# A change to a kernel

A Trainium2 kernel in raw Bass. Each change is traced through the code before it is run; then its result is given, and at the end why.

## The inputs

From the reference program:

~~~python
kernel_name = 'mk_adaln_ffn_d1_seqx_r4_bf0c65'
~~~

The reference program's inputs, by name, type and shape:

~~~text
x: float32 [32, 64, 1024]
cond_128: float32 [32, 128]
fside_S_0: float32 [64]
L0_cond_weight: float32 [64, 16, 9]
L0_cond_c_weight: float32 [64, 128]
L0_ffn_A_w: float32 [512, 1024]
L0_ffn_B_w: float32 [1024, 512]
L0_ffn_Wq_w: float32 [16, 1024]
L0_ffn_keys: float32 [64, 16]
~~~

## The kernel

This version passes the check below. Parts that the changes do not touch are left out, as marked.

~~~python
from contextlib import ExitStack
import concourse.bass as bass
from concourse import mybir
ALU = mybir.AluOpType
ACT = mybir.ActivationFunctionType
F32 = mybir.dt.float32
F32R = mybir.dt.float32r
P = 128
TAKEN = -float(2**127)
SCALING = 2.0
NT = 16
TW = 5
TS = 4
FP = 6
NP = (NT - 2 - FP) // 2
TB = 3
LD = FP + 2 * NP
NN = 8
NG = 4
TG = NT // NG
NH = NN // 2
CI = 16
R = 8
LB = 128
NM = LB + 1
LK = LB // 2
L = 1024
J = 512
RD = 16
JQ = J + RD
HB = JQ // 2
E = 64
RANK = 8
JC = J // P
D = 128
SMALL_CW, SMALL_C, SMALL_B, SMALL_K, SMALL_KH, SMALL_M = 0, 64, 96, 100, 164, 228
SMALL = 229
def adaln_ffn(nc, x_blocks, x_rows, conv_w, a_wq, b_w, small, out):
    with ExitStack() as ctx:
        def sb(name, shape, dt=F32):
            return ctx.enter_context(nc.sbuf_tensor(name, shape, dt))
        def ps(name, shape):
            return ctx.enter_context(nc.psum_tensor(name, shape, F32))
        def sem(name):
            return ctx.enter_context(nc.semaphore(name))
        XB, XN = 3, 4
        XE, XO = NN * (LK + 1), NN * LK
        XS, XG = XE + XO, NH * NM
        XW = XS + XO
# ... lines 50 to 52 left out
        x_lo = sb("x_lo", [P, 2, 3 * XO], F32R)
        x_nat = sb("x_nat", [P, XN, L])
        b_raw = x_nat
        w_raw = sb("w_raw", [P, 2, 2, P])
# ... lines 57 to 68 left out
        b_hi = sb("b_hi", [P, JC, L], F32R)
        b_lo = sb("b_lo", [P, JC, L], F32R)
# ... lines 71 to 74 left out
        zt_hi = sb("zt_hi", [P, 7, 2, P], F32R)
        zt_lo = sb("zt_lo", [P, 7, 2, P], F32R)
# ... lines 77 to 103 left out
        z_dram = nc.dram_tensor("z_dram", (2, 4, 32, 4, P), F32, kind="Internal").ap()
# ... lines 105 to 190 left out
        s_nm = sem("s_nm")
        s_e = sem("s_e")
        s_dve = sem("s_dve")
        s_alone = sem("s_alone")
        s_zg = sem("s_zg")
        s_zt = sem("s_zt")
        s_zo = sem("s_zo")
        s_zi = sem("s_zi")
        s_zthi = sem("s_zthi")
        s_ztlo = sem("s_ztlo")
        s_out = sem("s_out")
        s_added = sem("s_added")
        block = ctx.enter_context(nc.Block())
        STEPS = 7
        A_DVE = (5, 7)
        A_POOL = 6
        A_ACT = tuple(r for r in range(R) if r not in A_DVE and r != A_POOL)
        def a_hi_done(r):
            if r == A_POOL:
                return s_ahp, 1
            return (s_ahd, A_DVE.index(r) + 1) if r in A_DVE else (s_ahi, A_ACT.index(r) + 1)
        def x_split_count(t, half=1):
            return 2 * t + half + 1 if t < 2 else t + 3
        BP = 4
        def w_lo_done(g):
            return (s_wlop, 1) if g == 1 else (s_wlo, max(g, 1))
        def b_lo_done(c):
            return (s_blo, c) if c else (s_blop, BP)
        def x_lo_done(t, half=1):
            return s_xlo, x_split_count(t, half)
        def x_come(t):
            if t >= TW:
                return s_xe[t % 2], 16 * ((t - TW) // 2 + 1)
            return s_xb[t % XB], 16 * (t // XB + (t % XB == 2))
        def x_slot(t):
            return x_blk[:, t % 2 * XW:(t % 2 + 1) * XW] if t >= TW else x_blk[:, t % XB * XS:(t % XB + 1) * XS]
        def w_src(g):
            return w_raw[:, g] if g < 2 else w_late[:, g - 2]
        def out_count(t, k):
            return 2 * (t if t < FP else t - 2 * NP) + k + 1
        def zt_first(t):
            return 4 * (t % 2)
        def zt_of(tile):
            return zt_raw[tile % 2].rearrange("j tb c tl -> j c tb tl")
        def zt_half(tile, half):
            return a_raw[:, tile % 2, 0:J].rearrange("j (tb x) -> j tb x", tb=4)[:, :, 64 * half:64 * half + 64]
        def zt_at(zt, first, count):
            return zt[:, first:first + count].rearrange("j b c (tb tl) -> j (b c) tb tl", tb=4)
        def sums_at(s):
            return z_sums[:, s].rearrange("j tb (c tl) -> j c tb tl", c=JC)
        def pair_banks(m):
            if m == NP - 1:
                return p_conv[:, 0, :], p_conv[:, 1, :], p_conv[:, 2, :], p_t[:]
            return p_out[:, 0, :], p_out[:, 1, :], p_conv[:, 2, :], p_t[:]
        def rows_come(t):
            return s_xn[t % XN], 16 * (t // XN + 1)
        def x_part(x, t, half):
            if t == 0:
                return x[:, half * XG:(half + 1) * XG]
            if t == 1:
                return x[:, XE:XS] if half else x[:, 0:XE]
            return x[:, 0:XS] if t < TW else x[:, 0:3 * XO]
        def x_raw(t, half):
            return x_part(x_slot(t) if t < TW else x_slot(t)[:, NN:], t, half)
        def rows_done(t, ab=1):
            if t == 0:
                return s_hc, ab + 1
            return (s_hc, t + 2) if t < TW else (s_conv, 2 * t + ab + 1)
        def conv_rows(t, half=1):
            if t == 0 and half:
                return p_conv[:, 2, :].rearrange("q (ab kn) -> q ab kn", ab=2)
            return p_out[:] if t == 1 else p_conv[:, 0:2, 0:256] if t == 0 else p_conv[:, 0:2, :]
        def z_bank(t, k):
            return (p_out if t == 1 else p_z)[:, k, :]
        def u_bank(pair):
            return p_z[:, 1 - pair, :]
        def scores_at(t):
            return z_bank(t, 0)[:, HB:HB + (2 if t >= TS else 1) * E]
        def parts(t):
            if t == NT - 1:
                return ((p_out[:, 0, :], 0, 512), (p_out[:, 1, 0:256], 512, 768), (p_z[:, 0, 0:256], 768, 1024))
            return ((p_out[:, 0, :], 0, 512), (p_out[:, 1, :], 512, 1024))
        @block.sync
        def _(sp):
            def load_blocks(t):
                if t >= TW:
                    last = max(t - 2, TW - 1)
                    sp.wait_ge(s_xhi, x_split_count(last))
                    sp.wait_ge(*x_lo_done(last))
                elif t >= XB:
                    sp.wait_ge(s_xhi, x_split_count(t - XB))
                    sp.wait_ge(*x_lo_done(t - XB))
                sp.dma_start(x_slot(t)[:, 0:XS], x_blocks[t]).then_inc(x_come(t)[0], 16)
            def load_rows(t):
                if t >= XN:
                    sp.wait_ge(s_st[t % XN], 32 * (t // XN))
                else:
                    sp.wait_ge(*b_lo_done(t))
                sp.dma_start(x_nat[:, t % XN, :], x_rows[t]).then_inc(s_xn[t % XN], 16)
            def store(t, k):
                _, lo, hi = parts(t)[k]
                sp.wait_ge(s_added, out_count(t, k))
                sp.dma_start(out[t][:, lo:hi], x_nat[:, t % XN, lo:hi]).then_inc(s_st[t % XN], 16)
            def store_half(m, row, col, s):
                t, cols = FP + 2 * m + row, slice(col * J, (col + 1) * J)
                sp.wait_ge(s, m + 1)
                sp.dma_start(out[t][:, cols], x_nat[:, t % XN, cols]).then_inc(s_st[t % XN], 16)
            def load_b(k, rows, half):
                sp.dma_start(b_sums[(0, 1, 2, 2)[k]], b_w[:, 2 * rows:2 * rows + 2, half * J:(half + 1) * J]).then_inc(s_bt[k], 16)
            sp.dma_start(w_raw[:, 0], conv_w[:, 0]).then_inc(s_w[0], 16)
            for h in range(2):
                sp.dma_start(x_part(x_slot(0), 0, h), x_part(x_blocks[0], 0, h)).then_inc(s_x0[h], 16)
            for h in range(2):
                sp.dma_start(x_part(x_slot(1), 1, h), x_part(x_blocks[1], 1, h)).then_inc(s_x1[h], 16)
# ... lines 305 to 309 left out
            sp.dma_start(w_raw[:, 1], conv_w[:, 1]).then_inc(s_w[1], 16)
            for c in range(JC):
                sp.dma_start(b_raw[:, c, :], b_w[:, c]).then_inc(s_b[c], 16)
            load_blocks(4)
            def z_out(t):
                sp.wait_ge(s_zt, t + 1)
                if t >= 2:
                    sp.wait_ge(s_zi, 16 * (t - 1))
                for tb in range(4):
                    sp.dma_start(z_dram[t % 2, :, :, tb, :].rearrange("q jl x -> jl q x"),
                                 z_t[32 * tb:32 * tb + 32].rearrange("p (q x) -> p q x", q=4)).then_inc(s_zo, 16)
            def z_in(t):
                sp.wait_ge(s_zo, 64 * (t + 1))
                if 2 <= t < FP + 2:
                    sp.wait_ge(s_ztlo, t - 1)
                elif t >= FP + 2:
                    m = (t - FP - 2) // 2
                    sp.wait_ge(s_zsum, 3 * m + 3)
                    sp.wait_ge(*((s_z22lo, m + 1) if t % 2 else (s_z1lo, m + 1)))
                sp.dma_start(zt_raw[t % 2].rearrange("p tb c tl -> p (tb c tl)"),
                             z_dram[t % 2].rearrange("q jl tb x -> (q jl) (tb x)")).then_inc(s_zi, 16)
# ... lines 331 to 388 left out
            for k in range(XN):
                last = NT - XN + k
                sp.wait_ge(s_st[k], 32 * (last // XN) + 16 * len(parts(last)))
        @block.gpsimd
        def _(pool):
# ... lines 394 to 405 left out
            def split_w(g):
                pool.wait_ge(s_whi, g + 1)
                nc.gpsimd.tensor_tensor(w_lo[:, g % 2], w_raw[:, g], w_hi[:, g % 2].bitcast(F32), ALU.subtract).then_inc(s_wlop, 1)
            def split_b(c, piece):
                cols = slice(piece * L // BP, (piece + 1) * L // BP)
                pool.wait_ge(s_bhi, c + 1)
                nc.gpsimd.tensor_tensor(b_lo[:, c, cols], b_raw[:, c, cols], b_hi[:, c, cols].bitcast(F32),
                                        ALU.subtract).then_inc(s_blop, 1)
# ... lines 414 to 417 left out
        def _(act):
            def high(dst, src, s):
                nc.scalar.activation(dst, src, ACT.Copy).then_inc(s, 1)
            def split_w(g):
                act.wait_ge(s_w[g], 16)
                if g >= 2:
                    act.wait_ge(s_conv, 2 * TG * (g - 1))
                high(w_hi[:, g % 2], w_src(g), s_whi)
            def split_x(t, half=1):
                if t < 2:
                    act.wait_ge((s_x0, s_x1)[t][half], 16)
                else:
                    act.wait_ge(*x_come(t))
                if t >= 2:
                    act.wait_ge(s_conv, 2 * (t - 1))
                if t >= TW:
                    act.wait_ge(s_xd, 2 * (t - TW + 1))
                high(x_part(x_hi[:, t % 2], t, half), x_raw(t, half), s_xhi)
            def sum_w(g):
                act.wait_ge(s_ws, g)
                if g >= 2:
                    act.wait_ge(s_conv, 2 * TG * (g - 1))
                high(ws_hi[:, g % 2], ws_raw[:], s_wshi)
# ... lines 441 to 454 left out
            def add_u_shared(t):
                act.wait_ge(s_cs, t - TW + 1)
                if t == 2 * TG:
                    act.wait_ge(s_u, 2)
                if t > TW:
                    act.wait_ge(s_tr, 2 * (t - 1) + 1)
                both = p_conv[:, 0:2, :].rearrange("q ab (k n) -> q ab k n", n=NN)
                for n in range(NN):
                    at = t % TG * NN + n
                    last = nc.scalar.activation(both[:, :, :, n], both[:, 1, :, n].unsqueeze(1).to_broadcast([P, 2, LK]),
                                                ACT.Identity, bias=u[:, t // TG, at:at + 1])
                last.then_inc(s_cu, 1)
            def split_h(t):
                act.wait_ge(s_tr, 2 * (t + 1))
                if t >= 2:
                    act.wait_ge(s_z, t - 1)
                high(h_hi[:, t % 2], h_t[:], s_hhi)
            def split_a(r):
                act.wait_ge(s_a[r], 16)
                high(a_hi[:, r, :], a_raw[:, r, :], s_ahi)
            def split_b(c):
                act.wait_ge(s_b[c], 16)
                high(b_hi[:, c, :], b_raw[:, c, :], s_bhi)
            def split_z(t):
                if t == LD:
                    act.wait_ge(s_p2, NP)
                elif t == LD + 1:
                    act.wait_ge(s_p3, NP)
                elif t >= 2:
                    act.wait_ge(s_out, out_count(t - 2, 1))
                act.wait_ge(s_zi, 16 * (t + 1))
                high(zt_at(zt_hi, zt_first(t), 2), zt_of(t), s_zthi)
            def split_z1(m):
                if m:
                    act.wait_ge(s_p2, m)
                else:
                    act.wait_ge(s_out, out_count(FP - 2, 1))
                act.wait_ge(s_zi, 16 * (FP + 2 * m + 1))
                high(zt_at(zt_hi, 0, 2), zt_of(FP + 2 * m), s_z1hi)
            def split_z12(m):
                if m:
                    act.wait_ge(s_p6, m)
                act.wait_ge(s_zsum, 3 * m + 2)
                high(zt_at(zt_hi, 2, 2), sums_at(1), s_z12hi)
            def split_z34(m):
                if m:
                    act.wait_ge(s_p3, m)
                else:
                    act.wait_ge(s_out, out_count(FP - 1, 1))
                act.wait_ge(s_zsum, 3 * m + 3)
                high(zt_at(zt_hi, 4, 2), sums_at(0), s_z34hi)
            def split_z22(m):
                if m:
                    act.wait_ge(s_p4, m)
                act.wait_ge(s_zi, 16 * (FP + 2 * m + 2))
                high(zt_at(zt_hi, 6, 1), zt_of(FP + 2 * m + 1)[:, 2:4], s_z22hi)
            def split_bt(k):
                act.wait_ge(s_btsum, (1, 3, 2, 4)[k])
                high(bt_hi[:, k], b_sums[(0, 0, 1, 0)[k]], s_bthi)
            def copy_xy(m):
                x, y, _, _ = pair_banks(m)
                act.wait_ge(s_p1, m + 1)
                if m == 0:
                    act.wait_ge(s_added, out_count(FP - 1, 1))
                elif m < NP - 1:
                    act.wait_ge(s_c12, m)
                high(y, x, s_xy)
            def copy_yz(m):
                _, y, _, z = pair_banks(m)
                act.wait_ge(s_p6, m + 1)
                if m:
                    act.wait_ge(s_c21, m)
                high(z, y, s_yz)
            def copy_zx(m):
                x, _, _, z = pair_banks(m)
                act.wait_ge(s_p7, m + 1)
                act.wait_ge(s_c11, m + 1)
                high(x, z, s_zx)
            def take_q(i):
                act.wait_ge(s_zq, i + 1)
                if i == 0:
                    act.wait_ge(s_qz, 1)
                if 1 <= i < TS:
                    act.wait_ge(s_qtp, i)
                if i > TS:
                    act.wait_ge(s_qd, i - TS)
                query = z_bank(i, 1)[:, J - HB:HB]
                if i < TS:
                    high(q_w[:, 0:RD], query, s_q)
                else:
                    high(q_s[:].rearrange("t (k d) -> t k d", k=2), query.unsqueeze(1).to_broadcast([P, 2, RD]), s_q)
            def copy_q(i):
                act.wait_ge(s_qtp, i + 1)
                high(q_f[:], p_conv[:, 2, 0:P], s_qt)
            def split_q(i):
                act.wait_ge(s_qd, i - TS + 1)
                high(q_hi[:], q_x[:], s_qhi)
            def spread_q(i):
                act.wait_ge(s_qlo, i - TS + 1)
                act.wait_ge(s_scp, i)
                if i == TS:
                    act.wait_ge(s_qtz, 1)
                for b in range(4):
                    block = slice(32 * b, 32 * b + 32)
                    last = nc.scalar.activation(q_t[block, block], q_c[block, :], ACT.Copy)
                last.then_inc(s_qsp, 1)
            def split_keys():
                act.wait_ge(s_keys, 16)
                high(k_r[:, 0:E], sm[:, SMALL_K:SMALL_K + E], s_khi)
                high(k_hi[:], sm[:, SMALL_KH:SMALL_KH + E], s_khi)
            def exp(i):
                act.wait_ge(s_nm, i + 1)
                nc.scalar.activation(e_all[:], sc[:], ACT.Exp, bias=neg_max[:]).then_inc(s_e, 1)
# ... lines 568 to 609 left out
            for i in range(3, NT):
                m = (i - FP - 3) // 2
                if i > 3 and not (FP + 3 <= i < NT - 1 and i % 2):
                    take_q(i)
                if i < TS:
# ... lines 615 to 624 left out
                    copy_xy(m)
                if i == NT - 2:
                    copy_xy(NP - 1)
                if i + 3 < NT:
                    split_x(i + 3)
                if i <= FP:
                    split_z(i - 1)
                if i == FP + 1:
                    split_z1(0)
                if FP + 3 <= i < NT - 1 and i % 2:
                    split_z34(m)
                    split_z22(m)
                if TB < i < TB + 3:
                    split_bt(i - TB - 1)
                if TB + 2 <= i < TB + 4:
                    split_bt(i - TB)
                if i in (5, 7):
                    split_w(i // 2)
                    sum_w(i // 2)
                if i + 2 < NT:
                    split_h(i + 2)
                if FP + 2 <= i < NT - 2 and i % 2 == 0:
                    take_q(i + 1)
                if i >= FP + 2 and i % 2 == 0:
                    split_z12((i - FP - 2) // 2)
                if FP + 3 <= i < NT - 1 and i % 2:
                    split_z1(m + 1)
                    copy_yz(m)
                if i == NT - 2:
                    split_z34(NP - 1)
                    split_z22(NP - 1)
            copy_yz(NP - 1)
            split_z(NT - 2)
            copy_zx(NP - 1)
            split_z(NT - 1)
        @block.tensor
        def _(pe):
            def direct(t, half, ab, k, first, last):
                w, x = ((w_hi, x_hi), (w_hi, x_lo), (w_lo, x_hi))[k]
                blocks = x[:, t % 2, half * XG:(half + 1) * XG] if t == 0 else x[:, t % 2, 0:XS]
                samples = NH if t == 0 else NN
                even, odd = blocks[:, 0:samples * (LK + 1)], blocks[:, samples * (LK + 1):]
                for s, part in enumerate((odd, even[:, samples:]) if ab else (even[:, 0:samples * LK], odd)):
                    mm = nc.tensor.matmul(conv_rows(t, half)[:, ab, :], w[:, t // TG % 2, s, :], part,
                                          start=first and s == 0, stop=last and s == 1)
                return mm
            def products_u(pair):
                pe.wait_ge(s_cw, pair + 1)
                for g in (2 * pair, 2 * pair + 1):
                    mm = nc.tensor.matmul(u_bank(pair)[:, g % 2 * P:g % 2 * P + SMALL_KH - SMALL_C], cw[:, g].rearrange("d r c -> d (r c)"),
                                          sm[:, SMALL_C:SMALL_KH], start=True, stop=True)
                mm.then_inc(s_up, 1)
            def conv_first():
                pe.wait_ge(s_whi, 1)
                pe.wait_ge(s_xhi, 1)
                for ab in range(2):
                    direct(0, 0, ab, 0, True, False)
                pe.wait_ge(*x_lo_done(0, 0))
                for ab in range(2):
                    direct(0, 0, ab, 1, False, False)
                pe.wait_ge(s_wlo, 1)
                for ab in range(2):
                    mm = direct(0, 0, ab, 2, False, True)
                mm.then_inc(s_conv, 1)
                pe.wait_ge(s_xhi, 2)
                for ab in range(2):
# ... lines 691 to 693 left out
                    mm = direct(0, 1, ab, 1, False, True)
                mm.then_inc(s_conv, 1)
            def conv_direct(t, ks):
                if 0 in ks:
# ... lines 698 to 704 left out
                for k in ks:
# ... lines 706 to 709 left out
                    for ab in range(2):
                        mm = direct(t, 0, ab, k, k == 0, k == 1)
                        if k == 1:
                            mm.then_inc(s_conv, 1)
            def conv_products(t, dst, ws, part, onto):
                for k, (w, x) in enumerate(((ws[0], x_hi), (ws[1], x_hi), (ws[0], x_lo))):
                    if x is x_lo:
                        pe.wait_ge(*x_lo_done(t))
                    mm = nc.tensor.matmul(dst, w, x[:, t % 2, part * XO:(part + 1) * XO], start=k == 0 and not onto,
                                          stop=k == 2, skip_group_check=onto)
                return mm
            def conv_sum(t):
# ... lines 722 to 730 left out
                else:
                    pe.wait_ge(s_tr, 2 * t)
                conv_products(t, p_conv[:, 1, :], (ws_hi[:, g % 2, :], ws_lo[:, g % 2, :]), 1, False).then_inc(s_cs, 1)
            def conv_pair(t):
                g = t // TG
                pe.wait_ge(s_cu, t - TW + 1)
                for ab in range(2):
                    conv_products(t, p_conv[:, ab, :], (w_hi[:, g % 2, ab, :], w_lo[:, g % 2, ab, :]),
                                  2 * (1 - ab), True).then_inc(s_conv, 1)
            def conv(t):
                conv_direct(t, (0, 2, 1))
            def z_product(t, k, banks, chunks):
# ... lines 743 to 758 left out
                for r in chunks:
# ... lines 760 to 763 left out
                    for b in banks:
                        mm = nc.tensor.matmul(z_bank(t, b)[:, 0:HB], h[:, t % 2, r, :], a[:, r, b * HB:(b + 1) * HB],
                                              start=k == 0 and r == 0, stop=k == 2 and r == R - 1)
                        if k == 2 and r == R - 1:
                            mm.then_inc(s_zq if b else s_z, 1)
            def turn_q(i):
                pe.wait_ge(s_q, i + 1)
                if i == 0:
                    pe.wait_ge(s_ident, 1)
                    pe.wait_ge(s_u, 1)
                if i >= 1:
                    pe.wait_ge(s_qt, i)
                nc.tensor.transpose(p_conv[:, 2, 0:P], q_w[:], ident[:]).then_inc(s_qtp, 1)
            def scores(i):
                if i < TS:
                    pe.wait_ge(s_qt, i + 1)
                else:
                    pe.wait_ge(s_qsp, i - TS + 1)
                if i == TS:
                    pe.wait_ge(s_klo, 1)
                queries, keys = (q_t[:], k_r[:]) if i >= TS else (q_f[:], sm[:, SMALL_K:SMALL_K + E])
                nc.tensor.matmul(scores_at(i), queries, keys, start=True, stop=True).then_inc(s_scp, 1)
            def out_high(t, k):
                dst, start, stop = parts(t)[k]
                cols = slice(start, stop)
                if k == 0:
                    pe.wait_ge(s_zthi, out_count(t, 1) // 2)
                    pe.wait_ge(s_ztlo, out_count(t, 1) // 2)
                if t == LD:
                    pe.wait_ge((s_c22, s_c12)[k], NP - 1)
                elif k < 2 and t >= 1:
                    pe.wait_ge(s_added, out_count(t - 1, k))
                if t == 0:
                    pe.wait_ge(s_zg, 4)
                for c in range(JC):
                    if t == 0 and k == 0:
                        pe.wait_ge(s_bhi, c + 1)
                    block = zt_first(t) + c // 2
                    nc.tensor.matmul(dst, zt_hi[:, block, c % 2, :], b_hi[:, c, cols], start=c == 0, stop=False)
                    nc.tensor.matmul(dst, zt_lo[:, block, c % 2, :], b_hi[:, c, cols], start=False, stop=False)
            def out_low(t, k):
                dst, start, stop = parts(t)[k]
                for c in range(JC):
                    if t == 0 and k == 0:
                        pe.wait_ge(*b_lo_done(c))
                    mm = nc.tensor.matmul(dst, zt_hi[:, zt_first(t) + c // 2, c % 2, :], b_lo[:, c, start:stop], start=False, stop=c == JC - 1)
                mm.then_inc(s_out, 1)
            def out_part(t, k):
                out_high(t, k)
                out_low(t, k)
            def b_part(rows, half):
                at = slice(2 * rows, 2 * rows + 2), slice(half * J, (half + 1) * J)
                return b_hi[:, at[0], at[1]], b_lo[:, at[0], at[1]]
            def b_sum(k, m):
                if m == 0:
                    pe.wait_ge(s_bthi, k + 1)
                    pe.wait_ge(s_btlo, k + 1)
                return bt_hi[:, k], bt_lo[:, k]
            def product(dst, block, part, onto):
                high, low = part
                for c in range(2):
                    nc.tensor.matmul(dst, zt_hi[:, block, c, :], high[:, c, :], start=c == 0 and not onto, stop=False,
                                     skip_group_check=onto)
                    nc.tensor.matmul(dst, zt_lo[:, block, c, :], high[:, c, :], start=False, stop=False, skip_group_check=onto)
                for c in range(2):
                    mm = nc.tensor.matmul(dst, zt_hi[:, block, c, :], low[:, c, :], start=False, stop=c == 1, skip_group_check=onto)
                return mm
            def product_1(m):
                pe.wait_ge(s_z1hi, m + 1)
                pe.wait_ge(s_z1lo, m + 1)
                if m == 0:
                    pe.wait_ge(s_added, out_count(FP - 1, 0))
                elif m < NP - 1:
                    pe.wait_ge(s_c22, m)
                else:
                    pe.wait_ge(s_tr, 2 * NT)
                product(pair_banks(m)[0], 0, b_part(0, 0), False).then_inc(s_p1, 1)
            def product_5(m):
                pe.wait_ge(s_z12hi, m + 1)
                pe.wait_ge(s_z12lo, m + 1)
                if m:
                    pe.wait_ge(s_vadd, m)
                product(pair_banks(m)[2], 2, b_sum(0, m), False).then_inc(s_p5, 1)
            def product_2(m):
                pe.wait_ge(s_xy, m + 1)
                product(pair_banks(m)[0], 1, b_part(1, 0), True).then_inc(s_p2, 1)
            def product_6(m):
                if m == NP - 1:
                    pe.wait_ge(s_z12hi, m + 1)
                    pe.wait_ge(s_z12lo, m + 1)
                pe.wait_ge(s_xy, m + 1)
                product(pair_banks(m)[1], 3, b_sum(1, m), True).then_inc(s_p6, 1)
            def product_7(m):
                pe.wait_ge(s_z34hi, m + 1)
                pe.wait_ge(s_z34lo, m + 1)
                pe.wait_ge(s_yz, m + 1)
                product(pair_banks(m)[3], 4, b_sum(2, m), True).then_inc(s_p7, 1)
            def product_3(m):
                product(pair_banks(m)[1], 5, b_part(1, 1), True).then_inc(s_p3, 1)
            def product_4(m):
                pe.wait_ge(s_z22hi, m + 1)
                pe.wait_ge(s_z22lo, m + 1)
                pe.wait_ge(s_zx, m + 1)
                product(pair_banks(m)[3], 6, b_sum(3, m), True).then_inc(s_p4, 1)
            pe.wait_ge(s_ones, 1)
            nc.tensor.matmul(p_t[:].rearrange("p (r n) -> p r n", n=P), ones, ones.unsqueeze(1).to_broadcast([P, 4, P]),
                             start=True, stop=True)
            for _ in range(3):
                nc.tensor.matmul(p_conv[:, 2, 0:P], ones, ones, start=True, stop=True)
            products_u(0)
            products_u(1)
# ... lines 875 to 954 left out
        def _(dve):
            def low(dst, src, hi, s):
                nc.vector.tensor_tensor(dst, src, hi.bitcast(F32), ALU.subtract).then_inc(s, 1)
            def split_w(g):
                dve.wait_ge(s_whi, g + 1)
                low(w_lo[:, g % 2], w_src(g), w_hi[:, g % 2], s_wlo)
            def split_x(t, half=1):
                dve.wait_ge(s_xhi, x_split_count(t, half))
                low(x_part(x_lo[:, t % 2], t, half), x_raw(t, half), x_part(x_hi[:, t % 2], t, half), s_xlo)
            def sum_w(g):
                dve.wait_ge(s_w[g], 16)
                nc.vector.tensor_tensor(ws_raw[:], w_src(g)[:, 0], w_src(g)[:, 1], ALU.add).then_inc(s_ws, 1)
            def split_ws(g):
                dve.wait_ge(s_wshi, g)
                low(ws_lo[:, g % 2], ws_raw[:], ws_hi[:, g % 2], s_wslo)
            def differ(t, ab):
                if ab == 0:
                    dve.wait_ge(*x_come(t))
                else:
                    dve.wait_ge(s_xd, 2 * (t - TW) + 1)
                blocks = x_slot(t)
                nc.vector.tensor_tensor(blocks[:, NN:XE] if ab else blocks[:, XS:XW], blocks[:, ab * NN:ab * NN + XO],
                                        blocks[:, XE:XS], ALU.subtract).then_inc(s_xd, 1)
            def turn_h(t, part):
                h_rows = h_t[:].rearrange("l k (n c) -> l n k c", n=NN)
                dve.wait_ge(*rows_done(t, part))
                if t >= 1 and part == 0:
                    dve.wait_ge(s_hhi, t)
                    dve.wait_ge(s_hlo, t)
                if t == 0:
                    half = slice(part * NH, (part + 1) * NH)
                    dst, src = h_rows[:, half], h_c[:, 0, half, :].rearrange("q n (k c) -> q n k c", c=CI)
                else:
                    dst = h_rows[:, :, part * R // 2:(part + 1) * R // 2, :]
                    if t < TW:
                        src = h_c[:, t % 2, :, part * LK:(part + 1) * LK].rearrange("q n (k c) -> q n k c", c=CI)
                    else:
                        src = p_conv[:, part].rearrange("q (k c n) -> q n k c", n=NN, c=CI)
                nc.vector.transpose(dst, src).then_inc(s_tr, 1)
            def split_h(t):
                dve.wait_ge(s_hhi, t + 1)
                low(h_lo[:, t % 2], h_t[:], h_hi[:, t % 2], s_hlo)
            def split_a(r):
                dve.wait_ge(*a_hi_done(r))
                low(a_lo[:, r, :], a_raw[:, r, :], a_hi[:, r, :], s_alo)
            def round_a(r):
                dve.wait_ge(s_a[r], 16)
                nc.vector.tensor_copy(a_hi[:, r, :], a_raw[:, r, :]).then_inc(s_ahd, 1)
            def split_b(c):
                dve.wait_ge(s_bhi, c + 1)
                low(b_lo[:, c, :], b_raw[:, c, :], b_hi[:, c, :], s_blo)
            def split_z(t):
                dve.wait_ge(s_zthi, out_count(t, 1) // 2)
                low(zt_at(zt_lo, zt_first(t), 2), zt_of(t), zt_at(zt_hi, zt_first(t), 2), s_ztlo)
            def split_z1(m):
                dve.wait_ge(s_z1hi, m + 1)
                low(zt_at(zt_lo, 0, 2), zt_of(FP + 2 * m), zt_at(zt_hi, 0, 2), s_z1lo)
            def split_z12(m):
                dve.wait_ge(s_z12hi, m + 1)
                low(zt_at(zt_lo, 2, 2), sums_at(1), zt_at(zt_hi, 2, 2), s_z12lo)
            def split_z34(m):
                dve.wait_ge(s_z34hi, m + 1)
                low(zt_at(zt_lo, 4, 2), sums_at(0), zt_at(zt_hi, 4, 2), s_z34lo)
            def split_z22(m):
                dve.wait_ge(s_z22hi, m + 1)
                low(zt_at(zt_lo, 6, 1), zt_of(FP + 2 * m + 1)[:, 2:4], zt_at(zt_hi, 6, 1), s_z22lo)
            def sum_z31(m):
                a = FP + 2 * m
                dve.wait_ge(s_zi, 16 * (a + 2))
                step = JQ + 64
                ends = a_raw[:].rearrange("j r x -> j (r x)")[:, 0:2 * step].rearrange("j (s x) -> j s x", s=2)
                ends = ends[:, :, 0:J].rearrange("j s (tb x) -> j s tb x", tb=4)[:, :, :, 0:64]
                nc.vector.tensor_tensor(z_sums[:, :, :, 0:64], ends, zt_half(a + 1, 0).unsqueeze(1).to_broadcast([P, 2, 4, 64]),
                                        ALU.subtract).then_inc(s_zsum, 1)
            def sum_z2(m):
                dve.wait_ge(s_zsum, 3 * m + 1)
                nc.vector.scalar_tensor_tensor(out=z_sums[:, 1, :, 64:P], in0=zt_half(FP + 2 * m, 0), scalar=-1.0,
                                               in1=z_sums[:, 1, :, 0:64], op0=ALU.mult, op1=ALU.subtract).then_inc(s_zsum, 1)
            def sum_z4(m):
                dve.wait_ge(s_zsum, 3 * m + 2)
                nc.vector.scalar_tensor_tensor(out=z_sums[:, 0, :, 64:P], in0=zt_half(FP + 2 * m, 1), scalar=-1.0,
                                               in1=z_sums[:, 1, :, 64:P], op0=ALU.mult, op1=ALU.subtract).then_inc(s_zsum, 1)
            def sum_b(k):
                dst, other = ((0, 1), (0, 2), (1, 2), (0, 2))[k]
                for load in ((0, 1), (), (2,), (3,))[k]:
                    dve.wait_ge(s_bt[load], 16)
                nc.vector.tensor_tensor(b_sums[dst], b_sums[dst], b_sums[other], ALU.add).then_inc(s_btsum, 1)
            def split_bt(k):
                dve.wait_ge(s_bthi, k + 1)
                low(bt_lo[:, k], b_sums[(0, 0, 1, 0)[k]], bt_hi[:, k], s_btlo)
            def split_keys():
                dve.wait_ge(s_khi, 2)
                low(k_r[:, E:2 * E], sm[:, SMALL_KH:SMALL_KH + E], k_hi[:], s_klo)
            def turn_q(i):
                dve.wait_ge(s_q, i + 1)
                nc.vector.transpose(q_x[:], q_s[:]).then_inc(s_qd, 1)
            def split_q(i):
                dve.wait_ge(s_qhi, i - TS + 1)
                dve.wait_ge(s_scp, i)
                nc.vector.scalar_tensor_tensor(out=q_c[:], in0=q_hi[:].bitcast(F32), scalar=sm[:, SMALL_M:SMALL_M + 1],
                                               in1=q_x[:], op0=ALU.mult, op1=ALU.add).then_inc(s_qlo, 1)
            def copy_scores(i):
                dve.wait_ge(s_scp, i + 1)
                scored = scores_at(i)
                if i < TS:
                    nc.vector.tensor_copy(sc[:], scored).then_inc(s_dve, 1)
                else:
                    nc.vector.tensor_reduce(sc[:], scored.rearrange("t (k e) -> t e k", k=2), axis=mybir.AxisListType.X,
                                            op=ALU.add).then_inc(s_dve, 1)
            def step(i, n):
                dve.wait_ge(s_dve, STEPS * i + n)
            def step_alone(i, n):
                step(i, n)
                dve.sem_inc(s_alone, 1)
            def top_first(i):
                step_alone(i, 1)
                nc.vector.max(top_a[:], sc[:]).then_inc(s_dve, 1)
            def take_first(i):
                step(i, 2)
                nc.vector.tensor_scalar(neg_max[:], top_a[:, 0:1], -1.0, None, ALU.mult).then_inc(s_nm, 1)
                nc.vector.match_replace(sc_a[:], top_a[:], sc[:], TAKEN).then_inc(s_dve, 1)
            def top_second(i):
                step_alone(i, 3)
                nc.vector.max(top_b[:], sc_a[:]).then_inc(s_dve, 1)
            def take_second(i):
                step_alone(i, 4)
                nc.vector.match_replace(sc_b[:], top_b[:], sc_a[:], TAKEN).then_inc(s_dve, 1)
            def weigh(i):
                step(i, 5)
                dve.wait_ge(s_e, i + 1)
                nc.vector.scalar_tensor_tensor(out=e_top[:], in0=sc_b[:], scalar=TAKEN, in1=e_all[:],
                                               op0=ALU.is_equal, op1=ALU.mult, accum_out=e_sum[:]).then_inc(s_dve, 1)
            def invert(i):
                step(i, 6)
                nc.vector.reciprocal(e_inv[:], e_sum[:]).then_inc(s_dve, 1)
            def gate(i):
                step(i, 7)
                dve.wait_ge(s_z, i + 1)
                for k, lo, hi in ((1, HB, J), (0, 0, HB)):
                    es = slice(lo // RANK, hi // RANK)
                    nc.vector.scalar_tensor_tensor(
                        out=z_g[:, lo:hi].rearrange("t (e k) -> t e k", k=RANK),
                        in0=z_bank(i, k)[:, 0:hi - lo].rearrange("t (e k) -> t e k", k=RANK), scalar=e_inv[:, 0:1],
                        in1=e_top[:, es].unsqueeze(2).to_broadcast([P, es.stop - es.start, RANK]),
                        op0=ALU.mult, op1=ALU.mult).then_inc(s_zg, 1)
            def turn_z(i):
                dve.wait_ge(s_zg, 2 * (i + 1))
                if i >= 1:
                    dve.wait_ge(s_zo, 64 * i)
                nc.vector.transpose(z_t.rearrange("p (q c tl) -> p c q tl", q=4, c=JC),
                                    z_g[:].rearrange("p (c q jl) -> p c q jl", c=JC, q=4)).then_inc(s_zt, 1)
            def add(t, k):
                src, lo, hi = parts(t)[k]
                dve.wait_ge(s_out, out_count(t, k))
                if k == 0:
                    dve.wait_ge(*rows_come(t))
                nc.vector.scalar_tensor_tensor(out=x_nat[:, t % XN, lo:hi], in0=src, scalar=SCALING,
                                               in1=x_nat[:, t % XN, lo:hi], op0=ALU.mult, op1=ALU.add).then_inc(s_added, 1)
            def add_5(m):
                a, cols = FP + 2 * m, slice(J, 2 * J)
                dve.wait_ge(s_p5, m + 1)
                dve.wait_ge(*rows_come(a))
                dve.wait_ge(*rows_come(a + 1))
                both = x_nat[:, a % XN:a % XN + 2, cols]
                nc.vector.scalar_tensor_tensor(out=both, in0=pair_banks(m)[2].unsqueeze(1).to_broadcast([P, 2, J]), scalar=-SCALING,
                                               in1=both, op0=ALU.mult, op1=ALU.add).then_inc(s_vadd, 1)
            def add_half(m, row, col, bank, scale, s):
                rows = x_nat[:, (FP + 2 * m + row) % XN, col * J:(col + 1) * J]
                nc.vector.scalar_tensor_tensor(out=rows, in0=pair_banks(m)[bank], scalar=scale, in1=rows,
                                               op0=ALU.mult, op1=ALU.add).then_inc(s, 1)
            def add_11(m):
                dve.wait_ge(s_p2, m + 1)
                add_half(m, 0, 0, 0, SCALING, s_c11)
            def add_12(m):
                dve.wait_ge(s_vadd, m + 1)
                dve.wait_ge(s_p3, m + 1)
                add_half(m, 0, 1, 1, -SCALING, s_c12)
            def add_22(m):
                dve.wait_ge(s_vadd, m + 1)
                dve.wait_ge(s_zx, m + 1)
                add_half(m, 1, 1, 0, -SCALING, s_c22)
            def add_21(m):
                dve.wait_ge(s_p4, m + 1)
                add_half(m, 1, 0, 3, SCALING, s_c21)
            def add_bias(pair):
                gs = slice(2 * pair, 2 * pair + 2)
                dve.wait_ge(s_up, pair + 1)
                nc.vector.tensor_tensor(u[:, gs], u_bank(pair)[:, 0:2 * P].rearrange("c (g n) -> c g n", n=P)[:, :, 0:32],
                                        sm[:, SMALL_B + 2 * pair:SMALL_B + 2 * pair + 2].unsqueeze(2).to_broadcast([P, 2, 32]),
                                        ALU.add).then_inc(s_u, 1)
            dve.wait_ge(s_small, 16)
            nc.vector.tensor_copy(cw[:, 0:2], sm[:, SMALL_CW:SMALL_CW + 2 * CI].rearrange("d (g c) -> d g c", c=CI)
# ... lines 1147 to 1213 left out
            split_z(1)
            add(0, 0)
            split_h(4)
            for i in range(3, NT):
                m = (i - FP - 3) // 2
                if i + 3 < NT:
                    differ(i + 3, 0)
                copy_scores(i)
                top_first(i)
                if i + 3 < NT:
                    differ(i + 3, 1)
                take_first(i)
                if i <= FP + 1:
                    add(i - 3, 1)
                if FP + 5 <= i < NT - 1 and i % 2:
                    add_21(m - 1)
                top_second(i)
                take_second(i)
                weigh(i)
                invert(i)
                gate(i)
                turn_z(i)
                if i + 3 < NT:
                    split_x(i + 3)
                if i + 2 < NT:
                    turn_h(i + 2, 0)
                    turn_h(i + 2, 1)
                if i <= FP:
                    split_z(i - 1)
                if i == 3:
                    split_keys()
                if i in (5, 7):
                    split_w(i // 2)
                    split_ws(i // 2)
                if i == FP + 1:
                    split_z1(0)
                if TB < i < TB + 3:
# ... lines 1251 to 1257 left out
                    add_5(m)
                    split_z34(m)
                    split_z22(m)
                if i == FP + 2:
                    sum_z31(0)
                    sum_z2(0)
                elif i >= FP + 4 and i % 2 == 0:
                    sum_z31(m + 1)
                    add_12(m)
                    sum_z2(m + 1)
                if i in (4, 6):
                    sum_w(i // 2)
                if TS <= i + 1 < NT - 1:
                    turn_q(i + 1)
                if i <= FP + 1:
                    add(i - 2, 0)
                elif i == FP + 2:
                    add(FP - 1, 1)
                elif i % 2 == 0:
                    add_22(m)
                elif i < NT - 1:
                    add_11(m)
                if TS <= i + 1 < NT - 1:
                    split_q(i + 1)
                if i >= FP + 2 and i % 2 == 0:
                    sum_z4((i - FP - 2) // 2)
                if i + 2 < NT:
                    split_h(i + 2)
                if i == TB:
                    sum_b(2)
                if i >= FP + 2 and i % 2 == 0:
                    split_z12((i - FP - 2) // 2)
                if FP + 3 <= i < NT - 1 and i % 2:
                    split_z1(m + 1)
                if i == NT - 2:
                    split_z34(NP - 1)
                    split_z22(NP - 1)
                    add_21(NP - 2)
                    turn_q(NT - 1)
                    split_q(NT - 1)
            add_5(NP - 1)
            add_11(NP - 1)
            split_z(NT - 2)
            add_12(NP - 1)
            add_22(NP - 1)
            split_z(NT - 1)
            add(NT - 2, 0)
            add_21(NP - 1)
            add(NT - 2, 1)
            add(NT - 1, 0)
            add(NT - 1, 1)
            add(NT - 1, 2)
def laid_out(x, cond, bias, conv_w, cond_w, A_w, B_w, Wq_w, keys):
    import numpy as np
# ... lines 1312 to 1314 left out
    def by_kind(b):
        b = np.moveaxis(b, -1, -2)
        return np.concatenate([b[..., 0::2, :].reshape(*b.shape[:-2], -1), b[..., 1::2, :].reshape(*b.shape[:-2], -1)], axis=-1)
# ... lines 1318 to 1329 left out
    def chunked(m):
        return m.reshape(-1, 2, 32, 2, 2, 4).transpose(5, 2, 3, 1, 4, 0).reshape(P, R, -1)
# ... lines 1332 to 1336 left out
    small[:, SMALL_B:SMALL_B + NG] = np.tile(bias.reshape(NG, CI).T, (R, 1))
    small[:, SMALL_K:SMALL_K + E] = np.tile(keys.T, (P // RD, 1))
# ... lines 1339 to 1342 left out
_INS = ["x", "cond_128", "fside_S_0", "L0_cond_weight", "L0_cond_c_weight", "L0_ffn_A_w", "L0_ffn_B_w",
        "L0_ffn_Wq_w", "L0_ffn_keys"]
def kernel(**inputs):
# ... lines 1346 to 1350 left out
    for name, a in laid_out(*(np.asarray(inputs[n]) for n in _INS)).items():
        a = np.ascontiguousarray(a)
        arrays[f"in_{name}"] = a
        args.append(nc.dram_tensor(f"in_{name}", a.shape, mybir.dt.from_np(a.dtype), kind="ExternalInput").ap())
    args.append(nc.dram_tensor("out_dram", (NT, P, L), F32, kind="ExternalOutput").ap())
# ... lines 1356 to 1360 left out
~~~

## The check

Each version is built for the chip and then run in the instruction-level simulator with its race detector on. The run must end, and the outputs must be finite and agree with the reference within bounds. A version can fail by a data race, a semaphore race, a deadlock, NaN or inf, wrong values, a read of memory that it has not written, or a refusal by the build. The simulator fills memory that was never written with NaN and refuses most reads of bytes that still belong to an earlier tile.

## Change 1, to the kernel above

~~~diff
--- before.py
+++ after.py
@@ -14,6 +14,7 @@
 FP = 6
 NP = (NT - 2 - FP) // 2
 TB = 3
+SD = 2
 LD = FP + 2 * NP
 NN = 8
 NG = 4
@@ -200,6 +201,8 @@
         s_ztlo = sem("s_ztlo")
         s_out = sem("s_out")
         s_added = sem("s_added")
+        s_seed = sem("s_seed")
+        s_scaled = sem("s_scaled")
         block = ctx.enter_context(nc.Block())
         STEPS = 7
         A_DVE = (5, 7)
@@ -228,6 +231,12 @@
             return w_raw[:, g] if g < 2 else w_late[:, g - 2]
         def out_count(t, k):
             return 2 * (t if t < FP else t - 2 * NP) + k + 1
+        def seeded(t):
+            return SD <= t < FP
+        def part_done(t, k):
+            if seeded(t):
+                return s_scaled, 2 * (t - SD) + k + 1
+            return s_added, 2 * (t if t < SD else t - 2 * NP - (FP - SD)) + k + 1
         def zt_first(t):
             return 4 * (t % 2)
         def zt_of(tile):
@@ -289,7 +298,7 @@
                 sp.dma_start(x_nat[:, t % XN, :], x_rows[t]).then_inc(s_xn[t % XN], 16)
             def store(t, k):
                 _, lo, hi = parts(t)[k]
-                sp.wait_ge(s_added, out_count(t, k))
+                sp.wait_ge(*part_done(t, k))
                 sp.dma_start(out[t][:, lo:hi], x_nat[:, t % XN, lo:hi]).then_inc(s_st[t % XN], 16)
             def store_half(m, row, col, s):
                 t, cols = FP + 2 * m + row, slice(col * J, (col + 1) * J)
@@ -508,6 +517,16 @@
                     act.wait_ge(s_p4, m)
                 act.wait_ge(s_zi, 16 * (FP + 2 * m + 2))
                 high(zt_at(zt_hi, 6, 1), zt_of(FP + 2 * m + 1)[:, 2:4], s_z22hi)
+            def seed(t, k):
+                dst, lo, hi = parts(t)[k]
+                act.wait_ge(*part_done(t - 1, k))
+                if k == 0:
+                    act.wait_ge(*rows_come(t))
+                nc.scalar.activation(dst, x_nat[:, t % XN, lo:hi], ACT.Copy, scale=1.0 / SCALING).then_inc(s_seed, 1)
+            def scale(t, k):
+                src, lo, hi = parts(t)[k]
+                act.wait_ge(s_out, out_count(t, k))
+                nc.scalar.activation(x_nat[:, t % XN, lo:hi], src, ACT.Copy, scale=SCALING).then_inc(s_scaled, 1)
             def split_bt(k):
                 act.wait_ge(s_btsum, (1, 3, 2, 4)[k])
                 high(bt_hi[:, k], b_sums[(0, 0, 1, 0)[k]], s_bthi)
@@ -515,7 +534,7 @@
                 x, y, _, _ = pair_banks(m)
                 act.wait_ge(s_p1, m + 1)
                 if m == 0:
-                    act.wait_ge(s_added, out_count(FP - 1, 1))
+                    act.wait_ge(*part_done(FP - 1, 1))
                 elif m < NP - 1:
                     act.wait_ge(s_c12, m)
                 high(y, x, s_xy)
@@ -634,15 +653,25 @@
                 if FP + 3 <= i < NT - 1 and i % 2:
                     split_z34(m)
                     split_z22(m)
+                if SD + 2 <= i <= FP + 1:
+                    scale(i - 2, 0)
+                elif i == FP + 2:
+                    scale(FP - 1, 1)
                 if TB < i < TB + 3:
                     split_bt(i - TB - 1)
                 if TB + 2 <= i < TB + 4:
                     split_bt(i - TB)
+                if SD + 1 <= i <= FP:
+                    seed(i - 1, 0)
                 if i in (5, 7):
                     split_w(i // 2)
                     sum_w(i // 2)
                 if i + 2 < NT:
                     split_h(i + 2)
+                if SD + 2 <= i <= FP:
+                    scale(i - 2, 1)
+                if SD + 1 <= i <= FP:
+                    seed(i - 1, 1)
                 if FP + 2 <= i < NT - 2 and i % 2 == 0:
                     take_q(i + 1)
                 if i >= FP + 2 and i % 2 == 0:
@@ -791,22 +820,27 @@
                     pe.wait_ge(s_ztlo, out_count(t, 1) // 2)
                 if t == LD:
                     pe.wait_ge((s_c22, s_c12)[k], NP - 1)
+                elif seeded(t):
+                    pe.wait_ge(s_seed, 2 * (t - SD) + k + 1)
                 elif k < 2 and t >= 1:
-                    pe.wait_ge(s_added, out_count(t - 1, k))
+                    pe.wait_ge(*part_done(t - 1, k))
                 if t == 0:
                     pe.wait_ge(s_zg, 4)
                 for c in range(JC):
                     if t == 0 and k == 0:
                         pe.wait_ge(s_bhi, c + 1)
                     block = zt_first(t) + c // 2
-                    nc.tensor.matmul(dst, zt_hi[:, block, c % 2, :], b_hi[:, c, cols], start=c == 0, stop=False)
-                    nc.tensor.matmul(dst, zt_lo[:, block, c % 2, :], b_hi[:, c, cols], start=False, stop=False)
+                    nc.tensor.matmul(dst, zt_hi[:, block, c % 2, :], b_hi[:, c, cols], start=c == 0 and not seeded(t), stop=False,
+                                     skip_group_check=seeded(t))
+                    nc.tensor.matmul(dst, zt_lo[:, block, c % 2, :], b_hi[:, c, cols], start=False, stop=False,
+                                     skip_group_check=seeded(t))
             def out_low(t, k):
                 dst, start, stop = parts(t)[k]
                 for c in range(JC):
                     if t == 0 and k == 0:
                         pe.wait_ge(*b_lo_done(c))
-                    mm = nc.tensor.matmul(dst, zt_hi[:, zt_first(t) + c // 2, c % 2, :], b_lo[:, c, start:stop], start=False, stop=c == JC - 1)
+                    mm = nc.tensor.matmul(dst, zt_hi[:, zt_first(t) + c // 2, c % 2, :], b_lo[:, c, start:stop], start=False, stop=c == JC - 1,
+                                          skip_group_check=seeded(t))
                 mm.then_inc(s_out, 1)
             def out_part(t, k):
                 out_high(t, k)
@@ -832,7 +866,7 @@
                 pe.wait_ge(s_z1hi, m + 1)
                 pe.wait_ge(s_z1lo, m + 1)
                 if m == 0:
-                    pe.wait_ge(s_added, out_count(FP - 1, 0))
+                    pe.wait_ge(*part_done(FP - 1, 0))
                 elif m < NP - 1:
                     pe.wait_ge(s_c22, m)
                 else:
@@ -1223,7 +1257,7 @@
                 if i + 3 < NT:
                     differ(i + 3, 1)
                 take_first(i)
-                if i <= FP + 1:
+                if i <= SD + 1:
                     add(i - 3, 1)
                 if FP + 5 <= i < NT - 1 and i % 2:
                     add_21(m - 1)
@@ -1235,6 +1269,8 @@
                 turn_z(i)
                 if i + 3 < NT:
                     split_x(i + 3)
+                if i == SD + 1:
+                    add(i - 2, 0)
                 if i + 2 < NT:
                     turn_h(i + 2, 0)
                     turn_h(i + 2, 1)
@@ -1267,15 +1303,15 @@
                     sum_z2(m + 1)
                 if i in (4, 6):
                     sum_w(i // 2)
+                if i == SD + 1:
+                    add(i - 2, 1)
                 if TS <= i + 1 < NT - 1:
                     turn_q(i + 1)
-                if i <= FP + 1:
+                if i <= SD:
                     add(i - 2, 0)
-                elif i == FP + 2:
-                    add(FP - 1, 1)
-                elif i % 2 == 0:
+                elif FP + 4 <= i and i % 2 == 0:
                     add_22(m)
-                elif i < NT - 1:
+                elif FP + 3 <= i < NT - 1:
                     add_11(m)
                 if TS <= i + 1 < NT - 1:
                     split_q(i + 1)
~~~

### Trace

1. The diff in order.
   - `SD = 2`, and new semaphores `s_seed` and `s_scaled`.
   - `seeded(t)` is true for t = 2..5. `part_done` names `s_scaled` or `s_added`, and `store` waits on it.
   - ACT `seed` writes a `p_out` bank from `x_nat`. ACT `scale` writes `x_nat` from the bank.
   - `copy_xy(0)` and `product_1(0)` wait on `part_done`.
   - The ACT loop gains `scale` and `seed` calls.
   - `out_high` waits on `s_seed` and drops start for seeded tiles. `out_low` gains `skip_group_check`.
   - The DVE loop keeps `add` only for tiles 0, 1, 14 and 15, with add(1,0) and add(1,1) moved; the add_22 and add_11 conditions are rewritten.

2. Count of `s_added`. NP = (16-2-6)//2 = 4 and LD = 14. DVE runs add(0,0) before the loop. At i=3, `if i <= SD + 1: add(i - 3, 1)` gives add(0,1), then come add(1,0) and add(1,1). These are increments 1, 2, 3, 4. `part_done(0,0)` to `part_done(1,1)` give 1 to 4. The tail gives t=14: 2*(14-8-4)+k+1 = 5, 6, and t=15: 7, 8, 9. The tail order is add(14,0), add(14,1), add(15,0..2), so the numbers agree. Inside the loop `if i <= SD` never fires, since i starts at 3.

3. Count of `s_scaled`. ACT at i=4 runs scale(2,0) then scale(2,1): 1, 2. At i=5: 3, 4. At i=6: 5, 6. At i=7 scale(5,0): 7. At i=8 scale(5,1): 8. The formula 2(t-2)+k+1 gives 7 and 8 for t=5. One engine increments in order, so no wait can be met by another increment.

4. Count of `s_seed`. At i=3 come seed(2,0), seed(2,1); at i=6, seed(5,0), seed(5,1). The values 1..8 match the wait `2 * (t - SD) + k + 1`.

5. Does a matmul without start add onto the seed? The Trainium skill's PSUM page says ScalarE writes neither set nor clear the written bits, and a matmul without the first flag adds where the bit is set. For t=2 the last PE writer of `p_out[:, 0, :]` and `p_out[:, 1, :]` is out(1,k), whose first matmul starts and covers all 512 columns of the bank. The bits therefore stand over all 128 partitions and 512 columns. Tiles 3..5 never clear them. The other printed PE users of `p_out`, conv_rows(1) and z_bank(1), belong to tile 1, whose output products come after them. The sum is x/2 + z·B, and `scale` by 2 gives x + 2zB, which equals the old add. No value error appears.

6. Is anyone still on the bank when the seed writes? seed(2,0) waits `s_added` >= 3, which is add(1,0), the reader. seed(3,0) waits `s_scaled` >= 1, its own engine's completed read. PE out(2,0) waits for `s_seed` >= 1. scale(2,0) waits for `s_out` >= 5. Each hand-over of the bank has a semaphore, and the removed direct PE wait on the add follows through seed.

7. Is `x_nat` ordered? seed(t,0) waits rows_come(t); seed(t,1) follows on the same queue and reads the other half. scale(t,k) writes after s_out, which follows `s_seed` for the same half, so the seed's read has completed. `store` waits for `s_scaled`, and the next load_rows waits for `s_st`. These accesses are closed.

8. The handoff to the pairs. product_1(0) waits `s_scaled` >= 7 before it starts on bank 0. copy_xy(0) waits `s_scaled` >= 8 before writing bank 1. scale(5,1) at i=8 precedes copy_xy with m=0, whose m first becomes 0 at i=9. The ACT wait on its own queue cannot block.

9. The rewritten DVE branches. add_22 formerly ran at even i after 8, so i = 10, 12, 14; `FP + 4 <= i` gives the same. add_11 formerly ran at 9, 11, 13; `FP + 3 <= i < NT - 1` with even i already taken gives the same, since at i=8 neither branch fires.

10. Can the moved waits make a cycle? At i=3 ACT runs split_z(2), seed(2,0), split_h(5), seed(2,1). DVE runs turn_z(3), split_x(6), add(1,0), turn_h(5), split_z(2), add(1,1), turn_q(4). seed(2,0) needs add(1,0), which DVE issues before it needs ACT's split_h(5), so these two engines do not cross. seed(2,1) needs add(1,1), which DVE reaches after its split_z(2), fed by ACT's earlier split_z(2). This too is acyclic.

11. A middle trip, i=5. DVE's turn_q(6) needs take_q(6) at ACT's i=6, so ACT must first pass scale(3,1) and seed(4,1). scale(3,1) needs PE out(3,1), which needs seed(3,1) from ACT's i=4 and zt of tile 3, split earlier. Nothing printed makes that product need DVE work beyond turn_q(6). Whether PE queues it behind scores(6), or behind a product of h(7), lies in the omitted PE loop. The old add(3,1) came only at DVE's i=6 after scores(6), so the new wait is earlier by part of a trip. That is the thin place.

12. The row loads. seed(4,0) at ACT's i=5 needs rows 4, which need tile 0's stores, `s_added` >= 2, done at DVE's i=3. Rows 5 need tile 1's stores, `s_added` >= 4, also now done at i=3. The add of tile 1 came forward too, leaving two trips. SP's order is among the omitted lines.

13. Legality. ACT reads SBUF fp32 and writes PSUM fp32, and the reverse, with an immediate scale. `ACT.Copy` into PSUM is fp32, a 4-byte write the skill allows. Two more semaphores add no buffer.

14. Weighing. Counts, bits, bank hand-overs and row hand-overs all close. The remaining risk is a hang through the unseen PE or SP order at scale(i-2,1) before take_q(i+1), or at add(1,1) before turn_q(4); no printed line produces one. The riskiest new access is the matmul onto a seeded bank, closed by `pe.wait_ge(s_seed, 2 * (t - SD) + k + 1)` and the bits left by tile 1. The forecast is a pass, with deadlock next.

Verdict before the run: it passes the check (chance of passing: 75 in 100).

### Result

The version passed the check. It also gave the right result on a Trainium2 chip.

## Why change 1 passed

A near version deadlocked:

~~~text
DeadlockException: Deadlock detected!
simulate(): machine quiescent with 6 timeline(s) still parked — deadlock:
  Core 0: ACT waits for DVE, DVE waits for ACT.
  Core 0: ACT is stuck at I-558 (EventSemaphore, just before kernel.py:525): s_added (Sem220) is 2 and must be >= 3. DVE I-2917 (TensorScalarPtr, kernel.py:1145) would add 1, but comes 2 instructions after I-2914, where DVE is stuck; 6 more instructions would add to it.
  Core 0: DVE is stuck at I-2914 (StreamTranspose, kernel.py:1084): s_q (Sem195) is 4 and must be >= 5. ACT I-566 (Activation, kernel.py:429) would add 1, but comes 5 instructions after I-558, where ACT is stuck; 11 more instructions would add to it.
[cut]
~~~

From that version to this one:

~~~diff
--- before.py
+++ after.py
@@ -1258,5 +1258,5 @@
                     differ(i + 3, 1)
                 take_first(i)
-                if i <= SD + 2:
+                if i <= SD + 1:
                     add(i - 3, 1)
                 if FP + 5 <= i < NT - 1 and i % 2:
@@ -1270,4 +1270,6 @@
                 if i + 3 < NT:
                     split_x(i + 3)
+                if i == SD + 1:
+                    add(i - 2, 0)
                 if i + 2 < NT:
                     turn_h(i + 2, 0)
@@ -1302,7 +1304,9 @@
                 if i in (4, 6):
                     sum_w(i // 2)
+                if i == SD + 1:
+                    add(i - 2, 1)
                 if TS <= i + 1 < NT - 1:
                     turn_q(i + 1)
-                if i <= SD + 1:
+                if i <= SD:
                     add(i - 2, 0)
                 elif FP + 4 <= i and i % 2 == 0:
~~~

The easiest place to break is the crossing of ACT and DVE in trip i=3. ACT runs `seed(2, 0)` and `seed(2, 1)` there, waiting for `s_added` 3 and 4, and issues `take_q(4)` only in trip 4. DVE, in its own trip 3, runs `turn_q(4)`, which waits for `s_q` 5, the increment of that same `take_q(4)`. So add(1, 0) and add(1, 1) must stand before `turn_q(4)` on DVE. The two `if i == SD + 1:` blocks put them there: `add(i - 2, 0)` after `split_x(i + 3)`, and `add(i - 2, 1)` just before `turn_q(i + 1)`.

The near version issued add(1, 0) after `turn_q(4)`, under `if i <= SD + 1:`, and add(1, 1) only in trip 4. Its message shows the circle: ACT parked with `s_added` at 2 needing 3, DVE parked at the StreamTranspose with `s_q` at 4 needing 5. The missing add sits 2 instructions behind that transpose, and the missing Activation 5 behind ACT's wait. The rule comes from the code's in-order queues and the message.

The accumulation holds because tile 1's starting matmuls leave the written bits set over both banks. By the PSUM page ScalarE writes leave those bits alone, so the seed is added to.

The trace in hindsight. No step that carries the verdict is false. Two slips do no harm: step 1 puts the adds of tiles 14 and 15 in the DVE loop, though they stand after it, and step 5's list of other printed PE users of `p_out` leaves out the products through `pair_banks`, which come only after tile 5. Steps 2 and 10 decided it: step 2 puts add(1,0) and add(1,1) in trip 3, and step 10 lists them before `turn_q(4)`. Step 10 left out that `turn_q(4)` needs `take_q(4)`, which ACT issues after both seeds; that is the very circle in the near version's message, and step 14 only names it as a remaining risk. Steps 4 and 5 gave the right counts and the right reason for the bits, and the chip's right result agrees. Steps 11 and 12 rested on left-out PE and SP order; the passing run settles that no hang arises there. Step 14 placed that risk in unseen lines, though the ACT and DVE part of the `turn_q(4)` circle is printed.

To carry over. When an engine is given a new wait on another engine's result, check that the other engine issues that result before any of its own waits on work queued behind the new wait, trip by trip where one loop runs a step ahead.
